# Transformer layers with local attention, causal attention, expert mixtures and FP4 feed-forward

A Trainium2 kernel in Tile, and a series of changes to it. Each change is traced through the code, then its result is given.

The kernel keeps the residual of four batches in SBUF as `self.x[b]` and runs local attention, an FP4-rounded feed-forward, mixtures of experts and causal attention on it. Many operands are split into two F16 halves, and the tensor engine accumulates their products in PSUM. Causal attention works in 16 units of four heads: `prep` writes queries and keys to `self.qkd[b]`, `stack` copies them into one of NS = 4 pairs of areas of `self.rw`, `maxima` finds row maxima, `back` forms exponentials and weighted sums, and `finish` and `project` normalise and project them. Generators interleave stages, loads from `self.rout` and weight loads. Order between dependent accesses comes from the recorded reads and writes of each tile, which become semaphore waits, except between two tensor engine instructions, which get queue order only; the only dependencies declared absent in the printed code are those between scatters to different rows of `self.rout`.

## The inputs

The reference program's inputs, by name, type and shape:

~~~text
L0_attn_x: float32 [4, 1024, 256]
L0_attn_W: float32 [32, 256]
L0_attn_b: float32 [32]
L0_ffn_w_gate: float32 [704, 256]
L0_ffn_w_up: float32 [704, 256]
L0_ffn_w_down: float32 [256, 704]
L1_attn_w_attn: float32 [768, 256]
L1_attn_b_attn: float32 [768]
L1_attn_w_proj: float32 [256, 256]
L1_attn_b_proj: float32 [256]
L1_ffn_gate_w: float32 [256, 8]
L1_ffn_gate_b: float32 [8]
L1_ffn_sw1: float32 [1, 256, 512]
L1_ffn_sb1: float32 [1, 512]
L1_ffn_sw2: float32 [1, 256, 256]
L1_ffn_sb2: float32 [1, 256]
L1_ffn_rw1: float32 [8, 256, 512]
L1_ffn_rb1: float32 [8, 512]
L1_ffn_rw2: float32 [8, 256, 256]
L1_ffn_rb2: float32 [8, 256]
~~~

## The kernel

This version passes the check below. Parts that the changes do not touch are left out, as marked.

~~~python
import math
from contextlib import ExitStack, contextmanager
import concourse.bass as bass
import concourse.tile as tile
from concourse import mybir
from concourse._compat import with_exitstack
from concourse.masks import make_identity
F16 = mybir.dt.float16
BF16 = mybir.dt.bfloat16
F32 = mybir.dt.float32
I32 = mybir.dt.int32
U32 = mybir.dt.uint32
AF = mybir.ActivationFunctionType
ALU = mybir.AluOpType
AX = mybir.AxisListType
PSUM = bass.MemoryType.PSUM
DRAM = bass.MemoryType.DRAM
P = 128
D = 256
B = 4
T = 1024
NT = T // P
I = 704
IH = I // 2
HD = 16
LK = 32
NF = 6
NE = 8
SL = 256
NJ = 2 * B * T // SL + NE - 1
RG = B * T
ROW = 2 * D + 16
WE = 4 * 2 * D + 4 * D
SX = 2.0 ** 11
SW = 2.0 ** 10
SB = 2.0 ** 12
SM = 2.0 ** 4
SCW = 2.0 ** 8
SB2 = SM * SW / SCW
SHARE = 0.5 / (SM * SW)
SH = 2.0 ** 6
SQ = 2.0 ** 2 / 4
SK = 2.0 ** 6
SY = 2.0 ** 8
NEG = -1e30
STEP_A = 5.5
LAST = 2
FRONT = 6
STEP_D = 1.5
QD = 1.0 + 2.0 ** -22
QABS = 2.0 ** 22 * (1.0 - 2.0 ** -21)
QONE = 2.0 ** 22 * (1.0 + 2.0 ** -20)
class Lane:
    def __init__(self):
        self.gens, self.credit, self.held = [], 0.0, False
    def add(self, *gens):
        self.gens += gens
    def release(self):
        self.held = False
    def step(self, dt):
        self.credit = min(self.credit + dt, 2 * dt)
        while self.gens and self.credit > 0 and not self.held:
            r = next(self.gens[0], self)
            if r is self:
                self.gens.pop(0)
                continue
            self.held = r == "half"
            self.credit -= r if isinstance(r, (int, float)) else 2.0
        if not self.gens:
            self.credit = min(self.credit, 0.0)
    def finish(self, gen):
        while gen in self.gens:
            self.held = False
            for _ in self.gens.pop(0):
                pass
class LnSums:
    def __init__(self, kern, x, n, t0, tag):
        self.kern, self.nc, self.x, self.t0, self.tag = kern, kern.nc, x, t0, tag
        self.s, self.nm = kern.st([P, 2, n], tag + "lsum"), kern.st([P, n], tag + "nm")
    def dump(self):
        return self.kern.rows.tile([P, D], BF16, tag="rdump", name=self.kern.name("rdump"))
    def sums(self, tiles):
        for i in tiles:
            self.nc.scalar.activation(
                self.dump(), self.x[:, self.t0 + i], AF.Copy, accum_out=self.s[:, 0, i : i + 1]
            )
    def squares(self, tiles):
        a, z = tiles[0], tiles[-1] + 1
        self.nc.vector.tensor_scalar(self.nm[:, a:z], self.s[:, 0, a:z], -1.0 / D, None, ALU.mult)
        for i in tiles:
            self.nc.scalar.activation(
                self.dump(), self.x[:, self.t0 + i], AF.Square, bias=self.nm[:, i : i + 1],
                accum_out=self.s[:, 1, i : i + 1],
            )
    def coef(self, scale):
        n = self.nm.shape[1]
        var = self.kern.st([P, n], self.tag + "var")
        self.nc.vector.tensor_scalar(var, self.s[:, 1], 1.0 / D, 1e-5, ALU.mult, ALU.add)
        return self.kern.ln_rstd(self.nm, var, scale, self.tag)
class Kern:
    def __init__(self, ctx, tc, ins, out):
        self.ctx, self.tc, self.nc, self.ins, self.out = ctx, tc, tc.nc, ins, out
        pool = lambda name, bufs=1, **kw: ctx.enter_context(tc.tile_pool(name=name, bufs=bufs, **kw))
        self.const = pool("const")
        self.small = pool("small", 2)
        self.dram = pool("dram", 1, space=DRAM)
        self.n = 0
    def name(self, s):
        self.n += 1
        return f"{s}_{self.n}"
    def big(self):
        return self.psum.tile([P, 2, 512], F32, tag="big", bufs=3, name=self.name("big"))
    def bank(self):
        return self.psum.tile([P, 512], F32, tag="bank", bufs=self.banks, name=self.name("bank"))
    def row_tiles(self, b):
        xs = self.rows.tile([P, NT, ROW], F16, tag="rxs", bufs=self.nrows, name=self.name("rxs"))
        xt = self.rows.tile([P, 4, T], F16, tag="rxt", bufs=2, name=self.name("rxt"))
        return xs, xt
    def st(self, shape, tag, dtype=F32, bufs=None):
        kw = {} if bufs is None else {"bufs": bufs}
        return self.small.tile(shape, dtype, tag=tag, name=self.name(tag), **kw)
    def consts(self):
        nc = self.nc
        self.ident = self.const.tile([P, P], F32, name="ident")
        make_identity(nc, self.ident)
# ... lines 126 to 158 left out
    def fp4_scale(self, src, pool, tag, scale, eng, v=None, bufs=1):
        nc = self.nc
        g, nb = src.shape[1], src.shape[3]
        st = lambda nm, dt=F32: pool.tile([P, g, nb], dt, tag=tag + nm, bufs=2, name=self.name(tag + nm))
# ... lines 163 to 168 left out
        m = pool.tile([P, g, 16, nb], F32, tag=tag + "m", name=self.name(tag + "m"), bufs=bufs)
# ... lines 170 to 173 left out
    def fp4_round(self, scaled, hi, lo, pool, tag, eng):
        nc = self.nc
        v, m, sh, sl = scaled
        shape = tuple(v.shape)
        bc = lambda a: a.unsqueeze(2).to_broadcast(shape)
        r = pool.tile(shape, F16, tag=tag + "r", name=self.name(tag + "r"), bufs=1)
        nc.vector.scalar_tensor_tensor(v, m, QONE, v, ALU.max, ALU.add)
        nc.vector.scalar_tensor_tensor(r, m, QONE, v, ALU.max, ALU.subtract, reverse1=True)
        nc.vector.tensor_tensor(hi, r, bc(sh), ALU.mult)
        eng.tensor_tensor(lo, r, bc(sl), ALU.mult)
    def mm3(self, out, lhs, rhs, first=True, last=True):
        n = len(lhs)
        for c in range(n):
            (ah, al), (bh, bl) = lhs[c], rhs[c]
            self.nc.tensor.matmul(out, ah, bh, start=first and c == 0, stop=False)
            self.nc.tensor.matmul(out, ah, bl, start=False, stop=False)
            self.nc.tensor.matmul(out, al, bh, start=False, stop=last and c == n - 1)
    def ffn_weights(self, keep):
        nc, ins = self.nc, self.ins
        self.wgu = {}
        with self.tc.tile_pool(name="wprep", bufs=1) as wp:
            for nm in ("w_gate", "w_up"):
                w = wp.tile([P, NF, D], F32, tag="wnat", bufs=2, name="nat_" + nm)
# ... lines 197 to 200 left out
                q = wp.tile([P, NF, 2, 16, 16], F16, tag="wq", bufs=2, name="q_" + nm)
                v = wp.tile([P, NF, 16, 16], F32, tag="w4v", bufs=2, name=self.name("w4v"))
                sc = self.fp4_scale(w.rearrange("p c (b j) -> p c j b", j=16), wp, "w4", SW, nc.vector, v, 2)
                self.fp4_round(sc, q[:, :, 0], q[:, :, 1], wp, "w4", nc.vector)
                t = wp.tile([P, 4, NF * P], F16, tag="wt", bufs=2, name="t_" + nm)
                for c in range(NF):
                    nc.sync.dma_start_transpose(t[:, :, c * P : (c + 1) * P], q[:, c].rearrange("p a j b -> p (a j b)"))
                w2 = keep.tile([P, 4, I], F16, bufs=1, name=nm)
# ... lines 209 to 213 left out
            w = wp.tile([P, 2, I], F32, name="nat_down")
            nc.scalar.dma_start(w, ins["L0_ffn_w_down"].rearrange("(c p) f -> p c f", p=P))
            q = wp.tile([P, NF, 2, 16, 16], F16, tag="wq", bufs=2, name="q_down")
# ... lines 217 to 219 left out
            vv = wp.tile([P, 2, 16, I // 16], F32, name="w4dv")
            sc = self.fp4_scale(w.rearrange("p c (b j) -> p c j b", j=16), wp, "w4d", SW, nc.gpsimd, vv)
            self.fp4_round(sc, v(q[:, :, 0, :I]), v(q[:, :, 1, :I]), wp, "w4d", nc.vector)
            self.wd = keep.tile([P, 2 * NF, D], F16, bufs=1, name="w_down")
            for c in range(2):
                nc.sync.dma_start_transpose(self.wd[:, :, c * P : (c + 1) * P], q[:, c].rearrange("p a f -> p (a f)"))
    def ffn(self, pool, batches):
# ... lines 227 to 229 left out
        hqs = [pool.tile([P, 2, 2, NF * P], F16, bufs=1, name=self.name("hq")) for i in range(2)]
# ... lines 231 to 233 left out
        def s0(k):
            b, q = divmod(k, npair)
            if q % 2 == 0:
                stats[k // 2] = LnSums(self, self.x[batches[b]], 4, 2 * q, "f")
            stats[k // 2].sums(range(2 * (q % 2), 2 * (q % 2) + 2))
        def s1(k):
            q = k % 2
            stats[k // 2].squares(range(2 * q, 2 * q + 2))
            if q:
                stats[k // 2] = stats[k // 2].coef(1.0)
        def p0(k):
            b, q = divmod(k, npair)
            x = self.x[batches[b]]
            xn = xns[k] = pool.tile([P, 2, 16, 16], F32, tag="axn", bufs=2, name=self.name("axn"))
            for i in range(2):
                c = 2 * (q % 2) + i
                sc, bi = (a[:, c : c + 1] for a in stats[k // 2])
                nc.scalar.activation(
                    xn[:, i].rearrange("p j b -> p b j"), x[:, 2 * q + i].rearrange("p (b j) -> p b j", j=16),
                    AF.Identity, scale=sc, bias=bi,
                )
        def p1a(k):
            xns[k] = self.fp4_scale(xns[k], pool, "x4", SX, nc.vector)
        def p1b(k):
            xq = pool.tile([P, 2, 2, 16, 16], F16, tag="axq", bufs=1, name=self.name("axq"))
            self.fp4_round(xns.pop(k), xq[:, :, 0], xq[:, :, 1], pool, "x4", nc.vector)
            xts[k] = pool.tile([P, 2 * 4, P], F16, tag="axt", bufs=3, name=self.name("axt"))
            self.pace = nc.sync.dma_start_transpose(xts[k], xq.rearrange("p i a j b -> p (i a j b)")).ins
        def p2(k):
            xt = xts.pop(k)
            h = hs[k] = pool.tile([P, 2, 16, I // 16], F32, tag="ah", bufs=3, name=self.name("ah"))
            for i in range(2):
                lhs = [(xt[:, 4 * i + c], xt[:, 4 * i + 2 + c]) for c in range(2)]
                ps = self.psum.tile([P, 3 * 512], F32, tag="gateup", bufs=2, name=self.name("gateup"))
# ... lines 268 to 275 left out
        def p3a(k):
            hs[k] = self.fp4_scale(hs[k], pool, "h4", SH, aside(k), bufs=2)
        def p3b(k):
            hq = hqs[k % 2]
            v = lambda a: hq[:, :, a, :I].rearrange("p i (j b) -> p i j b", j=16)
            self.fp4_round(hs.pop(k), v(0), v(1), pool, "h4", aside(k))
            hts[k] = pool.tile([P, 2, 2 * NF, P], F16, tag="aht", bufs=3, name=self.name("aht"))
            nc.sync.dma_start_transpose(hts[k].rearrange("p i c t -> p (i c) t"), hq.rearrange("p i a f -> p (i a f)"))
        def p4(k):
            ht = hts.pop(k)
            po = pos[k] = self.psum.tile([P, 2, D], F32, tag="down", bufs=1, name=self.name("down"))
            for i in range(2):
                self.mm3(
                    po[:, i],
                    [(ht[:, i, c], ht[:, i, NF + c]) for c in range(NF)],
                    [(self.wd[:, c], self.wd[:, NF + c]) for c in range(NF)],
                )
        def p5(k):
            x, q = self.x[batches[k // npair]], k % npair
            xt = x[:, 2 * q : 2 * q + 2]
            nc.vector.scalar_tensor_tensor(xt, pos.pop(k), 0.5 / (SH * SW), xt, ALU.mult, ALU.add)
        n = npair * len(batches)
        aside = lambda k: nc.vector if k >= n - LAST else nc.gpsimd
        def run(f, k):
            if 0 <= k < n:
                f(k)
# ... lines 302 to 315 left out
    def ln_split(self, xs, xt, x, act):
        nc = self.nc
        n = NT // 2
        xns = {}
        def normed(t, a, b):
            xn = xns[t] = self.rows.tile([P, 2, D], F32, tag="rxn", bufs=2, name=self.name("rxn"))
            for i in range(2):
                k = (t + i) % n
                nc.scalar.activation(xn[:, i], x[:, t + i], AF.Identity, scale=a[:, k : k + 1], bias=b[:, k : k + 1])
            nc.scalar.activation(xs[:, t : t + 2, :D], xn, AF.Copy)
        def split(t):
            eng = nc.vector if act else nc.gpsimd
            eng.tensor_tensor(xs[:, t : t + 2, D : 2 * D], xns.pop(t), xs[:, t : t + 2, :D], ALU.subtract)
        def turn(t):
            for i in range(t, t + 2):
                self.pace = nc.sync.dma_start_transpose(xt[:, :, i * P : (i + 1) * P], xs[:, i, : 2 * D]).ins
        for t0 in range(0, NT, n):
            if t0:
                yield "half"
            if act:
                s = LnSums(self, x, n, t0, "")
                s.sums(range(n))
# ... lines 338 to 340 left out
                a, b = s.coef(SX)
            else:
                a, b = self.ln_coef(x, range(t0, t0 + n), SX)
            for t in range(t0, t0 + n, 2):
# ... lines 345 to 353 left out
    def local_consts(self, bg):
        nc, ins = self.nc, self.ins
        self.band = [self.dram.tile([2, NT, P * 2 * P], F16, name=f"band{b}") for b in range(B)]
        z = self.zero.rearrange("p t f -> p (t f)")[:, : 2 * NT * 2 * P]
        for b in range(B):
            nc.scalar.dma_start(
                self.band[b].rearrange("a t (p f) -> p (a t) f", p=P), z.rearrange("p (a f) -> p a f", f=2 * P)
            )
        w = bg.tile([LK, D], F32, tag="gw", bufs=2, name="lw")
        nc.scalar.dma_start(w, ins["L0_attn_W"])
        q = bg.tile([LK, 2, D], F16, tag="gq", bufs=2, name="lwq")
        nc.scalar.activation(q[:, 0], w, AF.Copy, scale=SW)
        nc.vector.scalar_tensor_tensor(q[:, 1], w, SW, q[:, 0], ALU.mult, ALU.subtract)
        self.lw = self.const.tile([P, 4, LK], F16, name="lwt")
        nc.sync.dma_start_transpose(self.lw, q.rearrange("p a d -> p (a d)"))
        self.lb = self.const.tile([P, LK], F32, name="lb")
        nc.scalar.dma_start(self.lb, ins["L0_attn_b"].unsqueeze(0).to_broadcast((P, LK)))
    def local(self, b, pool):
# ... lines 372 to 383 left out
        lg = pool.tile([P, NT, LK], F32, tag="blg", bufs=1, name=self.name("blg"))
# ... lines 385 to 396 left out
        wq = pool.tile([P, 2, NT, LK], F16, tag="bwq", bufs=1, name=self.name("bwq"))
# ... lines 398 to 405 left out
        wt = self.rows.tile([P, 2, 2, NT, P], F16, tag="rxt", bufs=2, name=self.name("bwt"))
# ... lines 407 to 411 left out
        def add(t, po):
            nc.vector.scalar_tensor_tensor(x[:, t : t + 2], po, 1.0 / (SB * SX), x[:, t : t + 2], ALU.mult, ALU.add)
# ... lines 414 to 427 left out
    def moe_weights(self, bg):
# ... lines 429 to 431 left out
        def expert(w1, w2, dst, jobs, store=None):
            for c in range(2):
                jobs.append((w1[c * P : (c + 1) * P], (P, 2 * D), SW, pieces(dst[:, : 4 * 2 * D])[:, :, c], store))
            jobs.append((w2.rearrange("(c p) f -> p c f", p=P), (P, 2, D), SW, pieces(dst[:, 4 * 2 * D :]), store))
# ... lines 436 to 443 left out
        b2d = self.dram.tile([4, 32, D], F32, name="b2d")
# ... lines 445 to 453 left out
        t = bg.tile([P, D], F32, tag="gw", bufs=2, name="b2f")
        h = bg.tile([P, D], F16, tag="gq", bufs=2, name="b2h")
# ... lines 456 to 468 left out
    def splits(self, bg, jobs):
# ... lines 470 to 472 left out
        for i in range(n + 3):
# ... lines 474 to 483 left out
            if 1 <= i < n + 1:
# ... lines 485 to 487 left out
                if store or callable(dst):
                    q[k] = bg.tile([P, 2, *shape[1:]], F16, tag="gq", bufs=2, name=self.name("gq"))
                nc.scalar.activation(q[k][:, 0], w[k], AF.Copy, scale=scale)
                nc.scalar.activation(w[k], w[k], AF.Copy, scale=scale)
            if i < n:
                src, shape = jobs[i][:2]
                w[i] = bg.tile(list(shape), F32, tag="gw", bufs=2, name=self.name("gw"))
# ... lines 495 to 497 left out
    def moe_consts(self):
        nc, const = self.nc, self.const
        tile_ = lambda nm, shape, dt=F32: const.tile(shape, dt, name=nm)
        ints = lambda nm, shape: self.rows.tile(shape, I32, tag="int", bufs=1, name=nm)
# ... lines 502 to 518 left out
        self.cnt = [tile_(f"cnt{i}", [P, NE]) for i in range(2)]
        self.tei = tile_("tei", [P, NJ], I32)
        self.rowi = tile_("rowsi", [P, NJ], I32)
        self.te = tile_("te", [P, NJ])
        self.valid = tile_("valid", [P, NJ, 2])
# ... lines 524 to 543 left out
        k = ints("e0i", [P, NE])
        nc.gpsimd.iota(k, pattern=[[RG, NE]], base=0, channel_multiplier=0)
        self.e0 = tile_("e0", [P, NE])
        nc.vector.tensor_copy(self.e0, k)
# ... lines 548 to 550 left out
        nc.gpsimd.affine_select(
            self.tri, self.ones, pattern=[[1, P]], compare_op=ALU.is_gt, fill=0.0, base=0, channel_multiplier=-1
        )
        self.slots = [self.dram.tile([NE * RG, ROW // 2], I32, name=f"slots{i}") for i in range(2)]
        for sl in self.slots:
            v = sl.rearrange("(e r) f -> r e f", e=NE)
            for h in range(SL // P):
                nc.scalar.dma_start(v[h * P : (h + 1) * P], self.zero.bitcast(I32))
        self.rout = self.dram.tile([2 * B * T + NJ * SL, D], F32, name="rout")
        self.rwd = self.dram.tile([P, NE, WE], F16, name="rwd")
        self.xtd = [self.dram.tile([P, 4, T], F16, name=f"xtd{b}") for b in range(B)]
# ... lines 562 to 568 left out
    def gate(self, m, b):
        nc, tc = self.nc, self.tc
        pool, slots, cnt = self.rows, self.slots[m], self.cnt[m]
        xs, xt = self.row_tiles(b)
        one = lambda shape, nm, dt=F32: pool.tile(shape, dt, tag="c" + nm, name=self.name("c" + nm))
        prob, oh, mask = one([P, NT, NE], "pr"), one([P, 2, NT, NE], "oh"), one([P, NT, NE], "mask", BF16)
        id_ = xs[:, :, 2 * D : 2 * D + 8].bitcast(F32)
        nc.gpsimd.memset(xs[:, :, 2 * D + 8 :], 0.0)
        nc.gpsimd.tensor_copy(id_[:, :, 0], self.tokid[:, b * NT : (b + 1) * NT])
        yield from self.ln_split(xs, xt, self.x[b], m == 0)
        if b in self.kept[m]:
            nc.sync.dma_start(self.xtd[b], xt)
# ... lines 581 to 590 left out
        o1, o2 = oh[:, 0], oh[:, 1]
        bc = lambda a: a.unsqueeze(2).to_broadcast((P, NT, NE))
        row = lambda a: a.unsqueeze(1).to_broadcast((P, NT, NE))
        r = self.st([P, NT], "crr")
# ... lines 595 to 661 left out
    def shared(self, m, b, pool, xt=None):
        nc = self.nc
        cwt = self.cwt[b]
        if xt is None:
            xt = pool.tile([P, 4, T], F16, tag="cxt", bufs=1, name=self.name("cxt"))
# ... lines 667 to 671 left out
        for c in range(2):
            cs = slice(c * 4 * P, (c + 1) * 4 * P)
            ht = pool.tile([P, 2, 2, 4 * P], F16, tag="cht", bufs=1, name=self.name("cht"))
            for fc in range(2):
# ... lines 676 to 683 left out
                h = pool.tile([P, 4 * P], F32, tag="csh", bufs=1, name=self.name("csh"))
# ... lines 685 to 708 left out
    def slot_tiles(self, m, pool):
        nc = self.nc
        cnt = self.cnt[m]
        one = lambda shape, nm, dt=F32: pool.tile(shape, dt, tag="s" + nm, bufs=1, name=self.name("s" + nm))
# ... lines 713 to 746 left out
        row = one([P, NJ], "row")
        nc.vector.scalar_tensor_tensor(row, self.te, float(RG), r0, ALU.mult, ALU.add)
        nc.vector.tensor_copy(self.rowi, row)
        eo = one([NE, NJ], "eo")
        nc.vector.tensor_scalar(eo, self.te[:NE], self.rowf[:NE], None, ALU.is_equal)
        pb = self.bank()[:, : 4 * NJ].rearrange("p (c j) -> p c j", j=NJ)
        for c in range(4):
            nc.tensor.matmul(pb[:, c], self.rb1[:, c * P : (c + 1) * P], eo, start=True, stop=True)
        nc.vector.tensor_copy(self.bt[:, :2], pb[:, :2])
        nc.vector.tensor_scalar(self.bt[:, 2:], pb[:, 2:], SX * SW, None, ALU.mult)
        two = lambda a: a.unsqueeze(2).to_broadcast((P, NJ, 2))
        rk, v, w = one([P, NJ, 2], "rk"), self.valid, one([P, NJ, 2], "w")
        nc.vector.tensor_tensor(rk, two(r0), self.rank.unsqueeze(1).to_broadcast((P, NJ, 2)), ALU.add)
        nc.vector.tensor_tensor(v, rk, two(lo), ALU.is_ge)
        nc.vector.tensor_tensor(w, rk, two(hi), ALU.is_lt)
        nc.vector.tensor_tensor(v, v, w, ALU.mult)
        nc.vector.tensor_tensor(w, v, self.junk, ALU.mult)
        nc.vector.tensor_tensor(self.jv, self.junk, w, ALU.subtract)
    def routed(self, m, pool):
        nc, tc = self.nc, self.tc
        slots = self.slots[m]
        rw = self.rw
        DVE, SP = mybir.EngineType.DVE, mybir.EngineType.SP
        st = {}
        def load(j):
            r0 = nc.values_load(
                self.rowi[0:1, j : j + 1], engines=[SP], min_val=0, max_val=NE * RG - SL,
                skip_runtime_bounds_check_because="it starts SL rows before the end of a region at most",
            )
            rows = slots[bass.ds(r0, SL)]
            xt = pool.tile([P, 4, SL], F16, tag="crx", bufs=3, name=self.name("crx"))
            nc.sync.dma_start_transpose(xt, rows[:, :D].bitcast(F16))
            id_ = pool.tile([P, 2, 4], F32, tag="cid", bufs=3, name=self.name("cid"))
            with nc.allow_non_contiguous_dma("four numbers of each row"):
                nc.sync.dma_start(id_, rows.rearrange("(h p) f -> p h f", p=P)[:, :, D : D + 4].bitcast(F32))
            ev = nc.values_load(
                self.tei[0:1, j : j + 1], engines=[DVE], min_val=0, max_val=NE - 1,
                skip_runtime_bounds_check_because="an expert's number",
            )
            w = pool.tile([P, WE], F16, tag="cwe", bufs=3, name=self.name("cwe"))
            nc.vector.tensor_copy(w, rw[:, bass.ds(ev, 1)].rearrange("p o f -> p (o f)"))
            ids = pool.tile([P, 2], I32, tag="cids", bufs=3, name=self.name("cids"))
            idf = self.st([P, 2], "cidf")
            sc = self.st([P, 2], "csc", bufs=3)
            nc.vector.tensor_scalar(idf, id_[:, :, 1], self.te[:, j : j + 1], None, ALU.not_equal)
            nc.vector.tensor_tensor(sc, idf, id_[:, :, 3], ALU.mult)
            nc.vector.tensor_tensor(sc, sc, id_[:, :, 2], ALU.add)
            nc.vector.scalar_tensor_tensor(idf, idf, float(B * T), id_[:, :, 0], ALU.mult, ALU.add)
            nc.vector.tensor_tensor(idf, idf, self.valid[:, j], ALU.mult)
            nc.vector.tensor_tensor(ids, idf, self.jv[:, j], ALU.add)
            st[j] = xt, w, ids, sc
        def first(j):
# ... lines 799 to 809 left out
            h = pool.tile([P, 2, SL], F32, tag="crh", name=self.name("crh"))
            ht = pool.tile([P, 2, 2, SL], F16, tag="crt", name=self.name("crt"))
# ... lines 812 to 821 left out
        def second(j):
# ... lines 823 to 832 left out
            o = pool.tile([P, 2, D], F32, tag="cro", bufs=3, name=self.name("cro"))
            for i in range(2):
                nc.scalar.activation(o[:, i], po[:, i], AF.Copy, scale=sc[:, i : i + 1])
            for i in range(2):
                ins = nc.gpsimd.indirect_dma_start(
                    self.rout, bass.IndirectOffsetOnAxis(ap=ids[:, i : i + 1].bitcast(U32), axis=0), o[:, i], None
                ).ins
                if j or i:
                    tc.declare_no_dep(ins, group=f"rout{m}", reason="different rows")
                tc.add_to_no_dep_group(f"rout{m}", ins)
            self.scattered = ins
        load(0)
        for j in range(NJ + 1):
# ... lines 846 to 852 left out
    def load_experts(self, es):
        for e in es:
            with self.tc.issue_after(self.pace):
                self.nc.sync.dma_start(self.rw[:, e], self.rwd[:, e])
            yield
    def combine(self, n, buf, out=None):
        nc = self.nc
        for t in range(0, B * NT, n):
            y = buf(t // n)
            for k in range(2):
                r0 = k * B * T + t * P
                with self.tc.issue_after(self.pace):
                    nc.sync.dma_start(y[:, k], self.rout[r0 : r0 + n * P].rearrange("(i p) d -> p i d", p=P))
            b, tb = divmod(t, NT)
            xt = self.x[b][:, tb : tb + n]
            eng = nc.vector if out is not None or t < NT else nc.gpsimd
            eng.tensor_tensor(y[:, 0], y[:, 0], y[:, 1], ALU.add)
            eng.tensor_tensor(xt, xt, y[:, 0], ALU.add)
            if out is not None:
                nc.scalar.dma_start(out[b].rearrange("(n p) d -> p n d", p=P)[:, tb : tb + n], xt)
            yield
    def attn_weights(self, bg):
        nc, ins = self.nc, self.ins
        jobs = []
        for nm, dst, n in (("w_attn", self.wa, 6), ("w_proj", self.wp, 2)):
            for c in range(n):
                def turn(q, dst=dst[:, :, c * P : (c + 1) * P]):
                    nc.sync.dma_start_transpose(dst, q.rearrange("p a d -> p (a d)"))
                jobs.append((ins["L1_attn_" + nm][c * P : (c + 1) * P], (P, D), SW, turn, None))
        yield from self.splits(bg, jobs)
    def attn_consts(self, bg):
        nc, ins, const = self.nc, self.ins, self.const
        self.wa = const.tile([P, 4, 3 * D], F16, name="wa")
        self.wp = const.tile([P, 4, D], F16, name="wp")
        ba = ins["L1_attn_b_attn"]
        self.bqk = const.tile([P, 4], F32, name="bqk")
        with nc.allow_non_contiguous_dma("a bias by the partition"):
# ... lines 890 to 892 left out
        self.bv = const.tile([P, D], F32, name="bv")
        nc.scalar.dma_start(self.bv, ba[2 * D :].unsqueeze(0).to_broadcast((P, D)))
        self.bp = const.tile([P, D], F32, name="bp")
        nc.scalar.dma_start(self.bp, ins["L1_attn_b_proj"].unsqueeze(0).to_broadcast((P, D)))
        self.identb = const.tile([P, P], BF16, name="identb")
        nc.vector.tensor_copy(self.identb, self.ident)
        odd = const.tile([P, 2], I32, name="oddi")
        nc.gpsimd.iota(odd, pattern=[[1, 2]], base=0, channel_multiplier=1)
        nc.vector.tensor_scalar(odd, odd, 1, None, ALU.bitwise_and)
        par = const.tile([P, 2], F32, name="par")
        nc.vector.tensor_copy(par, odd)
        self.dmask = []
        kp = self.rows.tile([P, 6, P], F32, tag="rxt", bufs=2, name="kprep")
        low, zero = kp[:, 0], kp[:, 1]
        nc.gpsimd.memset(low, NEG)
        nc.gpsimd.memset(zero, 0.0)
        for i, sg in enumerate((1, -1)):
            m, e = kp[:, 2 + i], kp[:, 4 + i]
            nc.gpsimd.affine_select(m, zero, pattern=[[-sg, P]], compare_op=ALU.is_ge, fill=NEG, base=0, channel_multiplier=sg)
            nc.gpsimd.affine_select(e, low, pattern=[[-sg, P]], compare_op=ALU.is_equal, fill=0.0, base=-1, channel_multiplier=sg)
            d = const.tile([P, P], BF16, name=f"dmask{i}")
            nc.vector.scalar_tensor_tensor(d, e, par[:, i : i + 1], m, ALU.mult, ALU.add)
            self.dmask.append(d)
        self.qkd = [self.dram.tile([2, 2, D, T], F16, name=f"qkd{b}") for b in range(B)]
    def attention(self, pool, before):
        nc = self.nc
        NH = D // HD
        NS = 4
        rw = self.rw.rearrange("p e f -> p (e f)")
        arena = lambda i: rw[:, i * 2 * T : (i + 1) * 2 * T]
        qs = [arena(2 * i).rearrange("p (a t) -> p a t", a=2) for i in range(NS)]
        ks = [arena(2 * i + 1).rearrange("p (a t) -> p a t", a=2) for i in range(NS)]
        heads = lambda a: a.rearrange("p (t h d) -> p t h d", t=NT, d=32)
        va = [heads(rw[:, (2 * NS + 2 * i) * 2 * T : (2 * NS + 2 * i + 2) * 2 * T].bitcast(F32)) for i in range(2)]
        va.insert(1, pool.tile([P, NT, NH // 2, 32], F32, bufs=1, name=self.name("dva")))
        mxn = [pool.tile([P, P], F16, bufs=1, name=self.name("dmn")) for i in range(2)]
        with self.tc.issue_after(self.scattered):
            for i in range(NS):
                nc.gpsimd.memset(ks[i], SQ * SK * 4.0)
                if i < 3:
                    nc.gpsimd.memset(va[i], 0.0)
                    nc.gpsimd.memset(va[i][:, :, :, HD : HD + 1], 1.0 / SY)
            for k in mxn:
                nc.gpsimd.memset(k, 0.0)
        ys, xts = {}, {}
        def prep(b, e):
            if e == 0:
                x = self.x[b]
                xs, xts[b] = self.row_tiles(b)
                for _ in range(4):
                    next(before, None)
                    yield
                yield from self.ln_split(xs, xts[b], x, False)
                nc.gpsimd.tensor_tensor(x, x, self.bp.unsqueeze(1).to_broadcast((P, NT, D)), ALU.add)
            xt = xts[b]
            for i in range(2):
# ... lines 949 to 958 left out
                f = pool.tile([P, 2, 512], F32, tag="dqf", bufs=1, name=self.name("dqf"))
                q = pool.tile([P, 2, T], F16, tag="dqh", bufs=1, name=self.name("dqh"))
                v = lambda a: q[:, a].rearrange("p (h n) -> p h n", h=2)
                for o in (f, v(0)):
                    nc.scalar.activation(
                        o, ps, AF.Identity, scale=(SK if i else SQ) / (SX * SW), bias=self.bqk[:, fc : fc + 1]
                    )
                nc.gpsimd.tensor_tensor(v(1), f, v(0), ALU.subtract)
                nc.sync.dma_start(self.qkd[b][i, :, e * P : (e + 1) * P].rearrange("a p t -> p a t"), q)
                yield
            ps = self.big()
# ... lines 970 to 977 left out
            for i in range(2):
                nc.vector.scalar_tensor_tensor(
                    va[(2 * b + e) % 3][:, 4 * i : 4 * i + 4, :, :HD],
                    ps[:, i].rearrange("p (t h d) -> p t h d", t=4, d=HD), 1.0 / (SX * SW),
                    self.bv[:, e * P : (e + 1) * P].rearrange("p (h d) -> p h d", d=HD).unsqueeze(1)
                    .to_broadcast((P, 4, NH // 2, HD)),
                    ALU.mult, ALU.add,
                )
            yield
        def stack(u):
            b, g = divmod(u, 4)
            for s in range(2):
                nc.gpsimd.memset(qs[u % NS][64 * s + 32 : 64 * s + 64], 0.0)
            for i, st in ((0, qs[u % NS]), (1, ks[u % NS])):
                src = self.qkd[b][i, :, g * 64 : (g + 1) * 64].rearrange("a (p s r) t -> a s r p t", s=2, r=HD)
                for s in range(2):
                    for j, a in enumerate(((0, 0, 1), (0, 1, 0))[i]):
                        o = 64 * s + HD * j
                        nc.sync.dma_start(st[o : o + HD], src[a, s])
            yield
        def maxima(u):
            q, k = qs[u % NS], ks[u % NS]
            mx = pool.tile([P, 2, 2, 2, NT], F32, tag="dmx", name=self.name("dmx"))
            for t in range(NT):
                for p in range(2):
                    for c in range(1 + t // 4):
                        k0, k1 = 512 * c, min(512 * (c + 1), (t + 1) * P)
                        n = k1 - k0
                        ps = self.big()
                        for s in range(2):
                            o = 64 * s
                            last = k1 == (t + 1) * P
                            nc.tensor.matmul(
                                ps[:, s, :n], q[o : o + 64, p, t * P : (t + 1) * P],
                                k[o : o + 64, p, k0:k1], start=True, stop=not last,
                            )
                            if last:
                                nc.tensor.matmul(ps[:, s, n - P : n], self.identb, self.dmask[0], start=False, stop=True)
                        nc.vector.tensor_reduce(mx[:, c, :, p, t], ps[:, :, :n], AX.X, ALU.max)
                        yield n
            nc.vector.tensor_tensor(mx[:, 0, :, :, 4:], mx[:, 0, :, :, 4:], mx[:, 1, :, :, 4:], ALU.max)
            nc.vector.tensor_scalar(
                mxn[u % 2][:, : 4 * NT], mx[:, 0].rearrange("p s q t -> p (s q t)"), -1.0 / (4 * SQ * SK), None, ALU.mult
            )
            mt = pool.tile([P, P], F16, tag="dmt", name=self.name("dmt"))
            self.pace = nc.sync.dma_start_transpose(mt.unsqueeze(1), mxn[u % 2]).ins
            for s in range(2):
                nc.sync.dma_start(
                    q[64 * s + 3 * HD : 64 * s + 3 * HD + 1].rearrange("o p (t q) -> o (p t) q", q=P),
                    mt[16 * s : 16 * s + 16],
                )
        pend, late = [], []
        def products():
            po, kt, c0, pr, u, hf, last = pend.pop(0)
            b, g = divmod(u, 4)
            for i in range(4):
                v = va[(2 * b + g // 2) % 3][:, kt, 4 * (g % 2) + i]
                nc.tensor.matmul(
                    po[32 * i : 32 * i + 32, c0:], v, pr[i // 2][:, i % 2, : 512 - c0],
                    start=kt == 0, stop=last, tile_position=(0, 32 * i),
                )
            if last:
                o = pool.tile([P, 512], F32, tag="dpo", bufs=1, name=self.name("dpo"))
                nc.vector.tensor_copy(o, po)
                late.append([2, o, b, g, hf])
        def finish():
            if late:
                late[0][0] -= 1
            if not late or late[0][0] > 0:
                return
            _, o, b, g, hf = late.pop(0)
            if b not in ys:
                ys[b] = pool.tile([P, NT, 2, D], F16, tag="dys", name=self.name("dys"))
# ... lines 1051 to 1054 left out
            iv = self.st([P, 4, 4], "div")
            nc.vector.reciprocal(iv, trh[:, :, :, HD])
            yf = pool.tile([P, 4, 4, HD], F32, tag="dyf", name=self.name("dyf"))
            nc.vector.tensor_tensor(yf, trh[:, :, :, :HD], iv.unsqueeze(3).to_broadcast((P, 4, 4, HD)), ALU.mult)
            yv = lambda a: ys[b][:, 4 * hf : 4 * hf + 4, a, 64 * g : 64 * g + 64]
            yff = yf.rearrange("p t h d -> p t (h d)")
            nc.scalar.activation(yv(0), yff, AF.Copy)
            nc.gpsimd.tensor_tensor(yv(1), yff, yv(0), ALU.subtract)
        def back(u):
            q, k = qs[u % NS], ks[u % NS]
            for hf in range(2):
                po = self.bank()
                nk = 4 * hf + 4
                for kt in range(nk):
                    q0 = max(512 * hf, kt * P)
                    c0 = q0 - 512 * hf
                    n = 512 - c0
                    pr = []
                    for p in range(2):
                        ps = self.big()
                        for s in range(2):
                            o = 64 * s
                            diag = kt >= 4 * hf
                            nc.tensor.matmul(
                                ps[:, s, :n], k[o : o + 64, p, kt * P : (kt + 1) * P],
                                q[o : o + 64, p, q0 : 512 * (hf + 1)], start=True, stop=not diag,
                            )
                            if diag:
                                nc.tensor.matmul(ps[:, s, :P], self.identb, self.dmask[1], start=False, stop=True)
                        pt = pool.tile([P, 2, 512], F32, tag="dpt", bufs=3, name=self.name("dpt"))
                        nc.scalar.activation(pt[:, :, :n], ps[:, :, :n], AF.Exp, scale=1.0 / (4 * SQ * SK))
                        pr.append(pt)
                        if p == 0:
                            yield n
                    finish()
                    if pend:
                        products()
                    pend.append((po, kt, c0, pr, u, hf, kt == nk - 1))
                    yield n
        def project(b):
            x, y = self.x[b], ys[b]
            for t in range(NT):
                yt = pool.tile([P, 4, P], F16, tag="dyt", name=self.name("dyt"))
# ... lines 1098 to 1103 left out
                )
                nc.vector.scalar_tensor_tensor(x[:, t], po, 1.0 / (SY * SW), x[:, t], ALU.mult, ALU.add)
                yield
        nu = 4 * B
        cols = 2 * P * NT * (NT + 1) // 2
        jobs = []
        for u in range(nu):
            b, g = divmod(u, 4)
            if g % 2 == 0:
                jobs.append([prep(b, g // 2), u - 3.0, u - 1.75, 3 if g else 11, 0, None])
            jobs.append([stack(u), u - 1.65, u - 1.65, 1, 0, None])
            jobs.append([maxima(u), u - 1.3, u - 0.3, cols, 0, None])
# ... lines 1116 to 1155 left out
    def mixture(self, m, lane, rest):
        with self.tc.tile_pool(name=self.name("c"), bufs=2, reuse_waits="tile") as wk:
            def fill(bs):
                for b in bs:
                    yield from self.shared(m, b, wk, None if b in self.kept[m] else self.gated[b])
# ... lines 1161 to 1180 left out
    def run(self, stages):
        nc, tc = self.nc, self.tc
        pool = lambda name, bufs=1: tc.tile_pool(name=self.name(name), bufs=bufs, reuse_waits="tile")
        @contextmanager
        def psum(banks):
            with tc.tile_pool(name=self.name("psum"), bufs=1, space=PSUM, reuse_waits="tile") as self.psum:
                self.banks = banks
                yield
        @contextmanager
        def rows(n):
            with pool("rows") as self.rows:
                self.nrows = n
                yield
        xin = self.ins["L0_attn_x"]
        self.x = [self.const.tile([P, NT, D], F32, name=f"x{b}") for b in range(B)]
# ... lines 1196 to 1201 left out
        def prepare(bg):
            self.zero = self.rows.tile([P, NT, ROW], F16, tag="rxs", bufs=2, name="zero")
            nc.gpsimd.memset(self.zero, 0.0)
            self.local_consts(bg)
            yield
            self.moe_consts()
            self.attn_consts(bg)
            yield
            yield from self.moe_weights(bg)
            yield from self.attn_weights(bg)
        with rows(2):
# ... lines 1213 to 1239 left out
            with pool("rw") as rwp, psum(2):
                self.rw = rwp.tile([P, NE, WE], F16, name="rw")
# ... lines 1242 to 1246 left out
        with rows(1), pool("rw") as rwp, psum(2):
            self.rw = rwp.tile([P, NE, WE], F16, name="rw2")
            if len(stages) > 4:
                with pool("d", 2) as wk:
                    lane = Lane()
                    arena = lambda i: self.rw.rearrange("p e f -> p (e f)")[:, i * 2 * T : (i + 1) * 2 * T]
                    for b in (1, 3):
                        if b == 3:
                            xt = [arena(i).rearrange("p (a t) -> p a t", a=2) for i in (4, 6)]
                        else:
                            xt = self.rows.tile([P, 4, T], F16, tag="rxt", bufs=2, name=self.name("cxt"))
# ... lines 1258 to 1261 left out
                    buf = lambda i: wk.tile([P, 2, 2, D], F32, tag="cy", bufs=2, name=self.name("cy"))
# ... lines 1263 to 1269 left out
            elif len(stages) > 3:
                with pool("y") as wk:
# ... lines 1272 to 1274 left out
                    buf = lambda i: wk.tile([P, 2, 2, D], F32, tag="cy", bufs=2, name=self.name("cy"))
# ... lines 1276 to 1282 left out
_INS = [
# ... lines 1284 to 1288 left out
@with_exitstack
def kernel_body(ctx: ExitStack, tc: tile.TileContext, ins, out, stages="ABACDC"):
    Kern(ctx, tc, ins, out).run(stages)
_OUTS = [((B, T, D), "float32")]
def kernel(**inputs):
# ... lines 1294 to 1300 left out
    for name in _INS:
        a = _np.ascontiguousarray(inputs[name])
        arrays[f"in_{name}_dram"] = a
        aps[name] = nc.dram_tensor(f"in_{name}_dram", a.shape, _mybir.dt.from_np(a.dtype), kind="ExternalInput").ap()
    shape, dtype = _OUTS[0]
    out = nc.dram_tensor("out_0_dram", shape, _mybir.dt.from_np(_np.dtype(dtype)), kind="ExternalOutput").ap()
# ... lines 1307 to 1311 left out
~~~

## The check

Each version is built for the chip and then run in the instruction-level simulator with its race detector on. The run must end, and the outputs must be finite and agree with the reference within bounds. A version can fail by a data race (a PSUM bank conflict among them), a semaphore race, a deadlock, NaN or inf, wrong values, a read of memory that it has not written, or a refusal by the build. The simulator fills memory that was never written with NaN and refuses most reads of bytes that still belong to an earlier tile. Tile gives a tile its slot at its first write; tiles of one tag take their slots in the order in which the code first writes them, while other ready work may be reordered; a deadlock over slots is found when the kernel is built.

## Change 1, to the kernel above

~~~diff
--- before.py
+++ after.py
@@ -993,7 +993,7 @@
                 for s in range(2):
                     for j, a in enumerate(((0, 0, 1), (0, 1, 0))[i]):
                         o = 64 * s + HD * j
-                        nc.sync.dma_start(st[o : o + HD], src[a, s])
+                        (nc.sync, nc.scalar)[i].dma_start(st[o : o + HD], src[a, s])
             yield
         def maxima(u):
             q, k = qs[u % NS], ks[u % NS]
~~~

The change issues the copies in `stack` that fill `ks[u % NS]` from the scalar queue, while those that fill `qs[u % NS]` stay on the sync queue. Two things are to be checked: whether the scalar-queue reads of `self.qkd[b]` start only after `prep`'s sync-queue stores have landed, and whether each write into `ks[u % NS]` waits for the matmuls of the earlier unit that read it.

`prep` stores with `nc.sync.dma_start(self.qkd[b][i, :, e * P : (e + 1) * P].rearrange("a p t -> p a t"), q)`, 128 rows at a time, and `stack` reads 64 of them at `g * 64 : (g + 1) * 64`. `self.qkd[b]` is a tile of `self.dram`, so the read depends on the store, and the scalar sequencer waits for the store's semaphore before issuing the copy. The Trainium skill's page "DMA: Bandwidth & Descriptors" states that a shared queue does not order dependent DMAs and that the full completion count does. Leaving the sync queue therefore removes no protection.

Each unit fills rows 0–47 and 64–111 of `ks[u % NS]` with 2 × 3 copies of HD = 16 rows. With NS = 4 the next writer of that area is `stack(u + 4)`. The area is a view of the tracked tile `self.rw`, so every copy depends on the matmuls of `maxima` and `back` that read it, whichever queue issues it.

The scalar queue also runs `back`'s `AF.Exp`, which frees `big` slots for those matmuls. A copy depending on those matmuls is placed after them and after the exponentials they waited for, so no circle forms.

Verdict: it passes the check.

Result: the version passed the check.

## Change 2, to the kernel above

~~~diff
--- before.py
+++ after.py
@@ -1020,7 +1020,7 @@
                 mxn[u % 2][:, : 4 * NT], mx[:, 0].rearrange("p s q t -> p (s q t)"), -1.0 / (4 * SQ * SK), None, ALU.mult
             )
             mt = pool.tile([P, P], F16, tag="dmt", name=self.name("dmt"))
-            self.pace = nc.sync.dma_start_transpose(mt.unsqueeze(1), mxn[u % 2]).ins
+            nc.sync.dma_start_transpose(mt.unsqueeze(1), mxn[u % 2])
             for s in range(2):
                 nc.sync.dma_start(
                     q[64 * s + 3 * HD : 64 * s + 3 * HD + 1].rearrange("o p (t q) -> o (p t) q", q=P),
@@ -1058,8 +1058,8 @@
             nc.vector.tensor_tensor(yf, trh[:, :, :, :HD], iv.unsqueeze(3).to_broadcast((P, 4, 4, HD)), ALU.mult)
             yv = lambda a: ys[b][:, 4 * hf : 4 * hf + 4, a, 64 * g : 64 * g + 64]
             yff = yf.rearrange("p t h d -> p t (h d)")
-            nc.scalar.activation(yv(0), yff, AF.Copy)
-            nc.gpsimd.tensor_tensor(yv(1), yff, yv(0), ALU.subtract)
+            nc.vector.tensor_scalar(yv(0), yff, SY, None, ALU.mult)
+            nc.vector.scalar_tensor_tensor(yv(1), yff, SY, yv(0), ALU.mult, ALU.subtract)
         def back(u):
             q, k = qs[u % NS], ks[u % NS]
             for hf in range(2):
@@ -1076,8 +1076,8 @@
                             o = 64 * s
                             diag = kt >= 4 * hf
                             nc.tensor.matmul(
-                                ps[:, s, :n], k[o : o + 64, p, kt * P : (kt + 1) * P],
-                                q[o : o + 64, p, q0 : 512 * (hf + 1)], start=True, stop=not diag,
+                                ps[:, s, :n], k[o : o + 3 * HD + 1, p, kt * P : (kt + 1) * P],
+                                q[o : o + 3 * HD + 1, p, q0 : 512 * (hf + 1)], start=True, stop=not diag,
                             )
                             if diag:
                                 nc.tensor.matmul(ps[:, s, :P], self.identb, self.dmask[1], start=False, stop=True)
~~~

The change drops `maxima`'s update of `self.pace`, forms both halves of `yv` on the vector engine with a factor `SY`, and cuts `back`'s score matmuls to 49 rows. Two things are to be checked: whether `yv` carries `SY` exactly once, given `va`'s denominator column and `project`'s scale, and whether the dropped rows of `qs` and `ks` add nothing to the scores.

`va[i][:, :, :, HD : HD + 1]` holds `1.0 / SY` with SY = 256, so the denominator that `products` accumulates is the sum of the exponentials divided by 256. `iv` is its reciprocal, and `yf`, the product of `trh[:, :, :, :HD]` and `iv`, is already 256 times the averaged value. The new `nc.vector.tensor_scalar(yv(0), yff, SY, None, ALU.mult)` multiplies by 256 again, giving 65536 times the average. `ys[b]` is the F16 tile tagged `dys`, and F16 ends at 65504. Every average of magnitude 1 or more is stored as infinity. Nothing bounds an average below 1: the first token attends to itself alone, so its average is a whole projected value plus `self.bv`. Finite entries are 256 times too large too, since `project` removes `SY` once.

In each half of `qs`, `stack` zeroes rows 32–63, its copies fill rows 0–47, and `maxima` writes row 48. Rows 49–63 stay zero against the finite constant in `ks`, so dropping them changes no score. The fault is the doubled factor, which puts infinities into `dys`.

Verdict: it produces NaN or inf.

Result: the version produced NaN or inf.

~~~text
NonfiniteError: dys_2057_11911 has 2742 nonfinite elements, 8.367919921875%
~~~

## Change 3, on top of change 1

~~~diff
--- before.py
+++ after.py
@@ -324,8 +324,7 @@
                 nc.scalar.activation(xn[:, i], x[:, t + i], AF.Identity, scale=a[:, k : k + 1], bias=b[:, k : k + 1])
             nc.scalar.activation(xs[:, t : t + 2, :D], xn, AF.Copy)
         def split(t):
-            eng = nc.vector if act else nc.gpsimd
-            eng.tensor_tensor(xs[:, t : t + 2, D : 2 * D], xns.pop(t), xs[:, t : t + 2, :D], ALU.subtract)
+            nc.vector.tensor_tensor(xs[:, t : t + 2, D : 2 * D], xns.pop(t), xs[:, t : t + 2, :D], ALU.subtract)
         def turn(t):
             for i in range(t, t + 2):
                 self.pace = nc.sync.dma_start_transpose(xt[:, :, i * P : (i + 1) * P], xs[:, i, : 2 * D]).ins
@@ -865,9 +864,8 @@
                     nc.sync.dma_start(y[:, k], self.rout[r0 : r0 + n * P].rearrange("(i p) d -> p i d", p=P))
             b, tb = divmod(t, NT)
             xt = self.x[b][:, tb : tb + n]
-            eng = nc.vector if out is not None or t < NT else nc.gpsimd
-            eng.tensor_tensor(y[:, 0], y[:, 0], y[:, 1], ALU.add)
-            eng.tensor_tensor(xt, xt, y[:, 0], ALU.add)
+            nc.vector.tensor_tensor(y[:, 0], y[:, 0], y[:, 1], ALU.add)
+            nc.vector.tensor_tensor(xt, xt, y[:, 0], ALU.add)
             if out is not None:
                 nc.scalar.dma_start(out[b].rearrange("(n p) d -> p n d", p=P)[:, tb : tb + n], xt)
             yield
@@ -931,7 +929,7 @@
                 nc.gpsimd.memset(ks[i], SQ * SK * 4.0)
                 if i < 3:
                     nc.gpsimd.memset(va[i], 0.0)
-                    nc.gpsimd.memset(va[i][:, :, :, HD : HD + 1], 1.0 / SY)
+                    nc.gpsimd.memset(va[i][:, :, :, HD : HD + 1], 1.0)
             for k in mxn:
                 nc.gpsimd.memset(k, 0.0)
         ys, xts = {}, {}
@@ -963,7 +961,7 @@
                     nc.scalar.activation(
                         o, ps, AF.Identity, scale=(SK if i else SQ) / (SX * SW), bias=self.bqk[:, fc : fc + 1]
                     )
-                nc.gpsimd.tensor_tensor(v(1), f, v(0), ALU.subtract)
+                nc.vector.tensor_tensor(v(1), f, v(0), ALU.subtract)
                 nc.sync.dma_start(self.qkd[b][i, :, e * P : (e + 1) * P].rearrange("a p t -> p a t"), q)
                 yield
             ps = self.big()
~~~

The change moves subtractions in `split` and `prep` and the adds in `combine` to the vector engine, and sets `va`'s denominator column to 1.0. Two things are to be checked: whether `yv` reaches `project` with the factor `SY` that its `1.0 / (SY * SW)` removes, and whether the vector subtraction in `split` finishes writing `xs` before `turn` transposes it.

`va`'s denominator column is now 1.0, so `products` accumulates the plain sum of the exponentials beside the weighted values. `iv` is the reciprocal of that sum, and `yf` is the attention average without any factor. `finish` still writes `nc.scalar.activation(yv(0), yff, AF.Copy)`, and `yv(1)` is the remainder of the same unscaled number. `project` then adds `po` times `1.0 / (SY * SW)`. The factor SW is in the weights, because `attn_weights` passes `SW` for each job. The factor SY = 256 is in neither operand, so the division removes something that was never put in. The residual receives 1/256 of the projected attention, while `prep` adds `self.bp` in full. All numbers stay finite.

The vector subtraction in `split` writes `xs[:, t : t + 2, D : 2 * D]`, and `turn` transposes `xs[:, i, : 2 * D]`. The two ranges overlap in one tracked tile, so the transpose waits for the subtraction's semaphore, and this place holds.

The residual lacks 255/256 of the attention term, so the output misses the reference.

Verdict: it gives wrong values.

Result: the version gave wrong values.

~~~text
output 0 (4, 1024, 256): relative error 1.114e-01 (under 2e-2 is asked for); farthest at (0, 320, 123): 0.17493367195129395 for -8.395469665527344
~~~

## Change 4, on top of change 1

~~~diff
--- before.py
+++ after.py
@@ -324,8 +324,7 @@
                 nc.scalar.activation(xn[:, i], x[:, t + i], AF.Identity, scale=a[:, k : k + 1], bias=b[:, k : k + 1])
             nc.scalar.activation(xs[:, t : t + 2, :D], xn, AF.Copy)
         def split(t):
-            eng = nc.vector if act else nc.gpsimd
-            eng.tensor_tensor(xs[:, t : t + 2, D : 2 * D], xns.pop(t), xs[:, t : t + 2, :D], ALU.subtract)
+            nc.vector.tensor_tensor(xs[:, t : t + 2, D : 2 * D], xns.pop(t), xs[:, t : t + 2, :D], ALU.subtract)
         def turn(t):
             for i in range(t, t + 2):
                 self.pace = nc.sync.dma_start_transpose(xt[:, :, i * P : (i + 1) * P], xs[:, i, : 2 * D]).ins
@@ -865,9 +864,8 @@
                     nc.sync.dma_start(y[:, k], self.rout[r0 : r0 + n * P].rearrange("(i p) d -> p i d", p=P))
             b, tb = divmod(t, NT)
             xt = self.x[b][:, tb : tb + n]
-            eng = nc.vector if out is not None or t < NT else nc.gpsimd
-            eng.tensor_tensor(y[:, 0], y[:, 0], y[:, 1], ALU.add)
-            eng.tensor_tensor(xt, xt, y[:, 0], ALU.add)
+            nc.vector.tensor_tensor(y[:, 0], y[:, 0], y[:, 1], ALU.add)
+            nc.vector.tensor_tensor(xt, xt, y[:, 0], ALU.add)
             if out is not None:
                 nc.scalar.dma_start(out[b].rearrange("(n p) d -> p n d", p=P)[:, tb : tb + n], xt)
             yield
@@ -931,7 +929,7 @@
                 nc.gpsimd.memset(ks[i], SQ * SK * 4.0)
                 if i < 3:
                     nc.gpsimd.memset(va[i], 0.0)
-                    nc.gpsimd.memset(va[i][:, :, :, HD : HD + 1], 1.0 / SY)
+                    nc.gpsimd.memset(va[i][:, :, :, HD : HD + 1], 1.0)
             for k in mxn:
                 nc.gpsimd.memset(k, 0.0)
         ys, xts = {}, {}
@@ -963,7 +961,7 @@
                     nc.scalar.activation(
                         o, ps, AF.Identity, scale=(SK if i else SQ) / (SX * SW), bias=self.bqk[:, fc : fc + 1]
                     )
-                nc.gpsimd.tensor_tensor(v(1), f, v(0), ALU.subtract)
+                nc.vector.tensor_tensor(v(1), f, v(0), ALU.subtract)
                 nc.sync.dma_start(self.qkd[b][i, :, e * P : (e + 1) * P].rearrange("a p t -> p a t"), q)
                 yield
             ps = self.big()
@@ -1058,8 +1056,8 @@
             nc.vector.tensor_tensor(yf, trh[:, :, :, :HD], iv.unsqueeze(3).to_broadcast((P, 4, 4, HD)), ALU.mult)
             yv = lambda a: ys[b][:, 4 * hf : 4 * hf + 4, a, 64 * g : 64 * g + 64]
             yff = yf.rearrange("p t h d -> p t (h d)")
-            nc.scalar.activation(yv(0), yff, AF.Copy)
-            nc.gpsimd.tensor_tensor(yv(1), yff, yv(0), ALU.subtract)
+            nc.vector.tensor_scalar(yv(0), yff, SY, None, ALU.mult)
+            nc.vector.scalar_tensor_tensor(yv(1), yff, SY, yv(0), ALU.mult, ALU.subtract)
         def back(u):
             q, k = qs[u % NS], ks[u % NS]
             for hf in range(2):
~~~

The change moves several elementwise operations from gpsimd to vector, sets `va`'s denominator column to 1.0, and multiplies by `SY` when `finish` forms `yv`. Two things are to be checked: whether `SY` enters exactly once between `va`'s column and `project`'s scale, and whether `yv(1)` holds the remainder of the same scaled product that `yv(0)` rounds.

`va`'s column is 1.0, so the accumulated denominator is the plain sum of the exponentials and `yf` is the bare average y. `nc.vector.tensor_scalar(yv(0), yff, SY, None, ALU.mult)` stores 256·y in F16. `project` scales by `1.0 / (SY * SW)`, where SW comes from the jobs of `attn_weights`. The factor SY enters once and leaves once. The version it starts from also stored 256·y, through the column `1.0 / SY`, so the F16 range is used as it was.

`yv(1)` is `yff` times `SY` minus `yv(0)`, with the same `yff` and the same factor. Multiplying by 2^8 in the engine's fp32 arithmetic is exact, so the remainder belongs to the number that `yv(0)` rounded. The second instruction reads what the first wrote on the same engine; the Trainium skill's page "VectorE: DVE Perf Modes" says that the pipeline drain does not make such a read safe and that a semaphore does, and the tracked access to `ys[b]` supplies it.

The operations moved in `split`, `combine` and `prep` have SBUF operands on all 128 partitions, and their tile dependencies follow the new engine.

Verdict: it passes the check.

Result: the version passed the check.

## Change 5, on top of change 4

~~~diff
--- before.py
+++ after.py
@@ -864,8 +864,9 @@
                     nc.sync.dma_start(y[:, k], self.rout[r0 : r0 + n * P].rearrange("(i p) d -> p i d", p=P))
             b, tb = divmod(t, NT)
             xt = self.x[b][:, tb : tb + n]
-            nc.vector.tensor_tensor(y[:, 0], y[:, 0], y[:, 1], ALU.add)
-            nc.vector.tensor_tensor(xt, xt, y[:, 0], ALU.add)
+            eng = nc.vector if out is not None or t < NT else nc.gpsimd
+            eng.tensor_tensor(y[:, 0], y[:, 0], y[:, 1], ALU.add)
+            eng.tensor_tensor(xt, xt, y[:, 0], ALU.add)
             if out is not None:
                 nc.scalar.dma_start(out[b].rearrange("(n p) d -> p n d", p=P)[:, tb : tb + n], xt)
             yield
~~~

The change returns the two adds in `combine` to gpsimd for calls without `out` once `t` reaches `NT`, leaving the others on vector. Two things are to be checked: whether the gpsimd update of `self.x[b]` completes before `prep` normalises that batch and adds `self.bp`, and whether a `cy` slot is reloaded from `self.rout` only after the gpsimd adds have read it.

The `cy` buffer is `[P, 2, 2, D]`, so each step takes two row tiles, and 32 row tiles make 16 steps. The first four, with t < NT = 8, stay on vector, and the other twelve go to gpsimd when `out` is None, updating `self.x[1]` to `self.x[3]`. The diff changes the engine and leaves the order in which instructions are written. `ln_split`'s reads of `x` depend on the recorded gpsimd write and wait for its semaphore. `prep`'s gpsimd add of `self.bp` depends on that write and on those reads.

Between the two adds, `y[:, 0]` passes from one gpsimd instruction to the next. The Trainium skill's page "GPSIMD Engine Reference" warns about reading partitions that another core wrote; here each core reads its own 16 partitions, and the dependency is tracked as well.

`cy` has two slots, so step s + 2 reuses the slot of an earlier step. Its release depends on every accessor, including the second gpsimd add, and the sync loads wait for it. Those adds wait for their own loads, for earlier accesses of `x` and for earlier gpsimd instructions, none of which needs the slot's next tile, so they finish and free the slot.

Verdict: it passes the check.

Result: the version passed the check.

## Change 6, on top of change 4

~~~diff
--- before.py
+++ after.py
@@ -324,7 +324,8 @@
                 nc.scalar.activation(xn[:, i], x[:, t + i], AF.Identity, scale=a[:, k : k + 1], bias=b[:, k : k + 1])
             nc.scalar.activation(xs[:, t : t + 2, :D], xn, AF.Copy)
         def split(t):
-            nc.vector.tensor_tensor(xs[:, t : t + 2, D : 2 * D], xns.pop(t), xs[:, t : t + 2, :D], ALU.subtract)
+            eng = nc.vector if act else nc.gpsimd
+            eng.tensor_tensor(xs[:, t : t + 2, D : 2 * D], xns.pop(t), xs[:, t : t + 2, :D], ALU.subtract)
         def turn(t):
             for i in range(t, t + 2):
                 self.pace = nc.sync.dma_start_transpose(xt[:, :, i * P : (i + 1) * P], xs[:, i, : 2 * D]).ins
~~~

The change makes `split` in `ln_split` choose its engine again, vector when `act` is true and gpsimd otherwise. Two things are to be checked: whether `turn` transposes `xs` only after the gpsimd subtraction has written the remainder half, and whether an `rxn` slot is refilled by `normed` only after the gpsimd subtraction has read it.

`prep` calls `ln_split` with `False`, and `gate` passes `m == 0`, so gpsimd takes the subtraction for attention and for the second mixture. It writes `xs[:, t : t + 2, D : 2 * D]`, and `turn` transposes `xs[:, i, : 2 * D]` from the sync queue. These ranges overlap in one tracked tile, and the diff leaves the call order alone. The transpose therefore waits for the gpsimd instruction's completion semaphore, as a cross-engine read must. Both operands of the subtraction are SBUF tiles, so gpsimd can reach them.

`rxn` has bufs=2, and one `ln_split` uses four such tiles, at t = 0, 2, 4 and 6. The tile for t = 4 takes the slot of t = 0. That slot has two `AF.Identity` writes, one `AF.Copy` read and the subtraction's read as accessors, and its release depends on all four. The scalar write for t = 4 waits until gpsimd has read the old contents. The subtraction for t = 0 reads only what `normed(0)` produced and depends on nothing from t = 4, so it finishes, the slot comes free, and no circle closes.

Verdict: it passes the check.

Result: the version passed the check.
